# A change to a kernel

A Trainium2 kernel in raw Bass. Each change is traced through the code before it is run; then its result is given, and at the end why.

## The inputs

From the reference program:

~~~python
kernel_name = 'mk_gnn_resnorm_d2_gnn_r8_ab39b9'
~~~

The reference program's inputs, by name, type and shape:

~~~text
x: float32 [1024, 512]
src: int32 [16384]
dst: int32 [16384]
edge_weight: float32 [16384]
L0_gnn_W_gcn: float32 [2, 512, 512]
L0_gnn_b_gcn: float32 [2, 512]
L0_gnn_W_mlp: float32 [2, 512, 512]
L0_gnn_b_mlp: float32 [2, 512]
L1_gnn_W1: float32 [512, 512]
L1_gnn_b1: float32 [512]
L1_gnn_W2: float32 [512, 512]
L1_gnn_b2: float32 [512]
~~~

## The kernel

This version passes the check below. Parts that the changes do not touch are left out, as marked.

~~~python
from contextlib import ExitStack
import concourse.bass as bass
from concourse import mybir
F32 = mybir.dt.float32
F32R = mybir.dt.float32r
BF16 = mybir.dt.bfloat16
I32 = mybir.dt.int32
ALU = mybir.AluOpType
ACT = mybir.ActivationFunctionType
AX = mybir.AxisListType
P = 128
BANK = 512
SLOPE = 0.01
EPS = 1e-5
WINDOW = 12
REGION = 52
PITCH = 64
SLACK = 16
G = 16
R = 2
def gnn_resnorm(nc, x, src, dst, weight, wg, bg, wm, bm, w1, b1, w2, b2, out):
    N, D = x.shape
    E = src.shape[0]
    NB = N // P
    KD = D // P
    CH = E // P
    HALF = NB // 2
    COLS = NB * WINDOW
    NR = -(-(N - WINDOW + 1) // REGION)
    PER = E // N
    assert D == BANK and CH == P and N == 2 * BANK and NB == 8 and KD == 4 and CH * PER == N * PER * CH // N
    STEP = N // CH
    closing = [min(CH - 1, -(-(REGION * (r + 1) + SLACK) // STEP) - 1) for r in range(NR)]
# ... lines 34 to 36 left out
    AHEAD = 5
    LATE_END = NR - 1 - AHEAD
    BOUNDARIES = [(1, 4), (5, 8), (9, 12), (13, 14), (15, 16), (17, 19)]
# ... lines 40 to 45 left out
    NBATCH = len(BATCHES)
    batch_of = {b: n for n, (b, _) in enumerate(BATCHES)}
    with ExitStack() as ctx:
        start = (nc.sbuf_base + 31) // 32 * 32
        KB = 1024
        ADJ, ATH, B1, B2, WA, WB, SM = (start + k * KB for k in (0, 64, 96, 128, 160, 176, 192))
        SIZES = {F32: 4, F32R: 4, I32: 4, BF16: 2}
        cursor = {}
        def at(name, region, shape, dtype):
            size = SIZES[dtype]
            for n in shape[1:]:
                size *= n
            offset = cursor.get(region, region)
            cursor[region] = offset + (size + 31) // 32 * 32
            return nc.alloc_sbuf_tensor_at(name, shape, dtype, offset=offset)
        def again(region, skip=0):
            cursor[region] = region + skip
# ... lines 63 to 67 left out
        wgt_high = at("wgt_high", ATH, [P, KD, D], F32R)
        wgt_low = at("wgt_low", ATH, [P, KD, D], F32R)
        wm_high = at("wm_high", ATH, [P, KD, D], F32R)
        wm_raw = at("wm_raw", ATH, [P, KD, D], F32)
        cursor[ATH] -= 4 * KD * D
        wm_low = at("wm_low", ATH, [P, KD, D], F32R)
# ... lines 74 to 131 left out
        wm_next = at("wm_next", WB, [P, KD, D], F32)
# ... lines 133 to 135 left out
        ident = at("ident", SM, [P, P], F32)
# ... lines 137 to 147 left out
        LATE = cursor[SM]
# ... lines 149 to 153 left out
        HW = cursor[SM]
# ... lines 155 to 173 left out
        def columns(n):
            used[0] += n
            assert used[0] <= 200
            return small[:, used[0] - n:used[0]]
        deg, dinv, dis, power = columns(8), columns(8), columns(8), columns(8)
# ... lines 179 to 181 left out
        pidx, base_low, base_high, base = columns(1), columns(1), columns(1), columns(1)
        over_high, over_low, spill, off, off_sum = columns(1), columns(1), columns(1), columns(1), columns(1)
        ones_col = columns(1)
        bounds, jumps, jumped = columns(NR - 1), columns(NR - 1), columns(NR - 1)
        max_row = small[0:1, 199:200]
        psum = ctx.enter_context(nc.psum_tensor("psum", [P, 8, BANK], F32))
        flat = psum.rearrange("p b n -> p (b n)")
        FILL, WIDE = (5, 6, 7), (4, 5, 6, 7)
        ring = []
        fillers = {3: [("wgt0", 0, 1)], 7: [("wgt0", 1, 1), ("wgt0", 2, 1)],
                   15: [("wgt0", 3, 1)], 27: [("wc0", 0, 0), ("wc0", 0, 1)], 31: [("wc0", 1, 0), ("wc0", 1, 1)],
                   34: [("wc0", 2, 0)], 40: [("wc0", 2, 1), ("wc0", 3, 0)], 47: [("wc0", 3, 1), ("bias0", 0, 1)], 53: [("biasb0", 0, 1), ("wgt1", 0, 1)],
                   60: [("wgt1", 1, 1), ("wgt1", 2, 1)], 66: [("wgt1", 3, 1)], 73: [("bias1", 0, 1)],
                   79: [("biasb1", 0, 1), ("wc1", 0, 0)], 86: [("wc1", 0, 1)], 92: [("wc1", 1, 0)],
                   99: [("wc1", 1, 1)], 105: [("wc1", 2, 0)], 112: [("wc1", 2, 1)],
                   CH - 1: [("wc1", 3, 0), ("wc1", 3, 1)]}
        stops = sorted(set(closing) | set(fillers))
        filling = [(name, i) for c in sorted(fillers) for name, i, part in fillers[c] if part]
        loads = [0, 16, 28, 35, 41, 48, 61, 74, 80, 87, 93, 100, 106, 113]
        assert all(c - 1 in fillers for c in loads[1:])
        loads = dict(zip(loads, loads[1:] + [CH]))
        ring += [("prep", 0, 5), ("prep", 1, 6), ("prep", 2, 7), ("prep", 3, 4), ("prep", 4, 4), ("deg", 0, 4)]
        n_fill = [0]
        def in_ring(name, i, banks):
            ring.append((name, i, banks[n_fill[0] % len(banks)]))
            n_fill[0] += 1
        for name, i in filling:
            in_ring(name, i, FILL)
        for j in range(NB):
            in_ring("at", j, FILL)
        n_fill[0] = 0
# ... lines 213 to 222 left out
        def bank(name, i=0):
            return psum[:, place[(name, i)], :]
        def buffer_of(n):
            return max(0, n - 2) % 3
        def first_of(n):
            return BATCHES[n][0] if n < 3 else 0
        def copies(r):
            return sum(4 if q % 2 else 2 for q in range(r + 1))
        def ends_at(kind, b0, b1):
            if b0 > LATE_END:
                return late_ends[:, kind, :, b0 - LATE_END - 1:b1 - LATE_END, :]
            return bass.AP(tensor=(cnt if kind else adj), offset=REGION * (b0 + AHEAD) + WINDOW,
                           ap=[[NB * N, P], [N, NB], [REGION, b1 + 1 - b0], [1, WINDOW]])
        sem = lambda name: ctx.enter_context(nc.semaphore(name))
        dst_in, src_in, w_in = sem("dst_in"), sem("src_in"), sem("w_in")
        x_in, x_again_in = sem("x_in"), sem("x_again_in")
        wg_in, wm_in = sem("wg_in"), sem("wm_in")
        bg_in, bm_in, b1_in, b2_in = sem("bg_in"), sem("bm_in"), sem("b1_in"), sem("b2_in")
        w1_in, w2_in = sem("w1_in"), sem("w2_in")
        consts = sem("consts")
        prep = sem("prep")
        ident_ready = sem("ident_ready")
        edge_ready = sem("edge_ready")
        prep_done = sem("prep_done")
        low_high_ready, column_ready, weights_ready = sem("low_high_ready"), sem("column_ready"), sem("weights_ready")
        off_ready, spill_ready, flag_ready = sem("off_ready"), sem("spill_ready"), sem("flag_ready")
# ... lines 249 to 275 left out
        def deg_bank_free(eng):
            eng.wait_ge(deg_ready, 1)
        block = ctx.enter_context(nc.Block())
        @block.sync
        def _(sp):
            rows, by_k = "(c e) -> c e", "(k p) n -> p k n"
            sp.dma_start(dst_i[:], dst.rearrange(rows, e=P)).then_inc(dst_in, 16)
            sp.dma_start(src_i[:], src.rearrange(rows, e=P)).then_inc(src_in, 16)
            sp.dma_start(w_e[:], weight.rearrange(rows, e=P)).then_inc(w_in, 16)
            sp.dma_start(wg_raw[:], wg[0].rearrange(by_k, p=P)).then_inc(wg_in, 16)
            sp.dma_start(wm_raw[:], wm[0].rearrange(by_k, p=P)).then_inc(wm_in, 16)
            with nc.allow_non_contiguous_dma(reason="bias columns"):
                sp.dma_start(bg_raw[:], bg[0].rearrange("(k p) -> p k", p=P)).then_inc(bg_in, 16)
                sp.dma_start(b1_t, b1.rearrange("(k p) -> p k", p=P)).then_inc(b1_in, 16)
            sp.dma_start(bias_rows[2:3, :], bm[0:1, :]).then_inc(bm_in, 16)
            sp.wait_ge(done["wgt0"], KD)
            sp.dma_start(wg_raw[:], wg[1].rearrange(by_k, p=P)).then_inc(wg_in, 16)
            sp.dma_start(wm_next[:], wm[1].rearrange(by_k, p=P)).then_inc(wm_in, 16)
            sp.wait_ge(bg_split, 1)
            with nc.allow_non_contiguous_dma(reason="bias columns"):
                sp.dma_start(bg_raw[:], bg[1].rearrange("(k p) -> p k", p=P)).then_inc(bg_in, 16)
            sp.wait_ge(done["biasb0"], 1)
            sp.dma_start(bias_rows[2:3, :], bm[1:2, :]).then_inc(bm_in, 16)
            sp.wait_ge(done["biasb1"], 1)
            sp.dma_start(x_raw[:], x.rearrange(by_k, p=P)).then_inc(x_in, 16)
            sp.wait_ge(done["h1"], 2 * KD)
            sp.dma_start(xs[:], x.rearrange(by_k, p=P)).then_inc(x_again_in, 16)
            sp.wait_ge(done["h2"], NB)
            sp.dma_start(w1_raw[:], w1.rearrange(by_k, p=P)).then_inc(w1_in, 16)
            sp.dma_start(w2_raw[:], w2.rearrange(by_k, p=P)).then_inc(w2_in, 16)
            sp.wait_ge(taken["h2"], NB)
            sp.dma_start(bias_bc[:], b2.rearrange("(a n) -> a n", a=1).broadcast_to([P, D])).then_inc(b2_in, 16)
            for b in range(NB):
                sp.wait_ge(out_ready, b + 1)
                sp.dma_start(out[b * P:(b + 1) * P, :], xs[:, b, :]).then_inc(stored, 16)
            sp.wait_ge(stored, 16 * NB)
        @block.gpsimd
        def _(pool):
            loose = dict(allow_small_or_imprecise_dtypes=True)
            pool.iota(ramp[:], [[1, P]], base=0, channel_multiplier=0, **loose).then_inc(consts, 1)
            pool.iota(pidx, [[0, 1]], base=0, channel_multiplier=1, **loose).then_inc(consts, 1)
            pool.iota(base_low, [[0, 1]], base=-SLACK, channel_multiplier=STEP, **loose).then_inc(consts, 1)
            pool.iota(base_high, [[0, 1]], base=SLACK, channel_multiplier=STEP, **loose).then_inc(consts, 1)
            pool.iota(bounds, [[REGION, NR - 1]], base=REGION, channel_multiplier=0, **loose).then_inc(consts, 1)
            pool.memset(jumps[:, 0::2], float(2 * BANK - REGION)).then_inc(consts, 1)
            pool.memset(jumps[:, 1::2], float(-2 * BANK - REGION)).then_inc(consts, 1)
            pool.iota(ramp4[:], [[0, 4], [1, P]], base=0, channel_multiplier=0, **loose).then_inc(consts, 1)
            pool.memset(none[:], 0.0).then_inc(consts, 1)
            pool.memset(power, -0.5).then_inc(consts, 1)
            pool.memset(ones3[:], 1.0).then_inc(consts, 1)
            pool.memset(ones_col, 1.0).then_inc(consts, 1)
            def split_bg(l):
                pool.wait_ge(bg_in, 16 * (l + 1))
                if l == 1:
                    pool.wait_ge(done["bias0"], 1)
                pool.tensor_copy(bg_parts[:, :, 0], bg_raw[:]).then_inc(bg_high, 1)
                pool.wait_ge(bg_high, l + 1)
                pool.tensor_tensor(bg_parts[:, :, 1], bg_raw[:], bg_parts[:, :, 0].bitcast(F32),
                                   ALU.subtract).then_inc(bg_split, 1)
            def to_power(safe, res, count):
                pool.tensor_tensor(res, safe, power[:, 0:count], ALU.pow).then_inc(pow_ready, 1)
# ... lines 337 to 340 left out
            def add_loops(counts, read):
                diag = bass.AP(tensor=counts, offset=0, ap=[[NB * N, P], [N + P, NB], [1, P]])
                pool.tensor_tensor(diag, diag.bitcast(F32), ident[:].unsqueeze(1).broadcast_to([P, NB, P]),
                                   ALU.add).then_inc(diag_added, 1)
                pool.wait_ge(diag_added, 1)
                pool.tensor_tensor(cnt_sums[:], read[:, 0, :], read[:, 1, :], ALU.add).then_inc(sums_added, 1)
                for h in range(2, NB):
                    pool.wait_ge(sums_added, h - 1)
                    pool.tensor_tensor(cnt_sums[:], cnt_sums[:], read[:, h, :], ALU.add).then_inc(sums_added, 1)
# ... lines 350 to 359 left out
            def to_rstd(b, count):
                pool.wait_ge(var_ready, count)
                r = rstd[:, 2 * (b % 2):2 * (b % 2) + 2]
                pool.tensor_tensor(r[:, 1:2], r[:, 0:1], power[:, 0:1], ALU.pow).then_inc(rstd_ready, 1)
# ... lines 364 to 372 left out
        def _(act):
            def copy(dest, source, **kw):
                return act.activation(dest, source, ACT.Copy, **kw)
            act.wait_ge(prep_done, 1)
            copy(tables[:, 0:2].rearrange("p a c r -> p (a c) r"),
                 bank("prep", 0)[:, 0:2 * P].unsqueeze(2).broadcast_to([P, 2 * P, R]))\
                .then_inc(low_high_ready, 1)
            act.wait_ge(prep_done, 4)
            copy(tables[:, 2], bank("prep", 3)[:, 0:P].unsqueeze(2).broadcast_to([P, P, R])).then_inc(column_ready, 1)
            def split_wm(l):
                act.wait_ge(wm_in, 16 * (l + 1))
                if l == 1:
                    act.wait_ge(done["bias0"], 1)
                for k in range(KD):
                    copy(wm_high[:, k, :], (wm_next if l else wm_raw)[:, k, :]).then_inc(wm_high_ready, 1)
            def evacuate(r):
                d0 = REGION * r
                slot = psum[:, 2 * (r % 2):2 * (r % 2) + 2, :].rearrange("p k (h d) -> p k h d", d=PITCH)
                act.wait_ge(region_done, r + 1)
                if r % 2 == 0:
                    d1 = min(d0 + PITCH, N)
                else:
                    d1 = min(d0 + REGION, N)
                for n, (b0, b1) in enumerate(BOUNDARIES):
                    if b0 + AHEAD == r:
                        act.wait_ge(head_added, 2 * (n + 1))
                lead = WINDOW if r % 2 else 0
                copy(adj[:, :, d0 + lead:d1], slot[:, 0, :, lead:d1 - d0]).then_inc(evacuated, 1)
                copy(cnt[:, :, d0 + lead:d1], slot[:, 1, :, lead:d1 - d0]).then_inc(evacuated, 1)
                if r % 2:
                    last = min(r + 1, NR - 1)
                    for kind in range(2):
                        ends = bass.AP(tensor=psum, offset=(2 * (r % 2) + kind) * BANK,
                                       ap=[[8 * BANK, P], [PITCH, NB], [REGION, last + 1 - r], [1, WINDOW]])
                        copy(ends_at(kind, r, last), ends).then_inc(evacuated, 1)
            def upper_fill(name, i):
                act.wait_ge(done[name], i + 1)
                if name.startswith("biasb"):
                    if name == "biasb0":
                        copy(bias_t, bank(name)[:, 0:KD]).then_inc(taken[name], 1)
                    else:
                        copy(bias_bc[:], bank(name)).then_inc(taken[name], 1)
                elif name.startswith("bias"):
                    if name == "bias1":
                        act.wait_ge(done["biasb0"], 1)
                    copy(bias_rows[0:2, :], bank(name)[0:2, :]).then_inc(taken[name], 1)
                else:
                    dest = {"wgt0": wgt_high, "wgt1": wgt_high, "wc0": wca_high, "wc1": wcb_high}[name]
                    copy(dest[:, i, :], bank(name, i)).then_inc(high_made[name], 1)
            split_wm(0)
            for c in stops:
                if c in closing:
                    evacuate(closing.index(c))
                for name, i, part in fillers.get(c, []):
                    if part:
                        upper_fill(name, i)
                if c == 47:
                    split_wm(1)
            def upper_at(name, h, j):
                act.wait_ge(done[name], j + 1)
                if name == "at" and j == 0:
                    act.wait_ge(done["wc1"], KD)
                copy(at_high[:, h * HALF:(h + 1) * HALF, j * P:(j + 1) * P],
                     bank(name, j).rearrange("p (b n) -> p b n", b=HALF)).then_inc(high_made[name], 1)
            def upper_x(j):
                if j == 0:
                    act.wait_ge(x_in, 16)
                    act.wait_ge(dinv_ready, 1)
                copy(x_high[:, j, :], x_raw[:, j, :], scale=dinv[:, j:j + 1]).then_inc(x_high_made, 1)
# ... lines 442 to 454 left out
            def bias_row(n):
                act.wait_ge(taken["h1"], n + 1)
                act.activation(tmp[:, n % 3, :], tmp[:, n % 3, :], ACT.Identity,
                               bias=bias_t[:, n % KD:n % KD + 1]).then_inc(h1_biased, 1)
            def upper_row(n):
                h, f = divmod(n, KD)
                act.wait_ge(leaked, n + 1)
                copy(h1_high[:, f, h * BANK:(h + 1) * BANK], tmp[:, n % 3, :]).then_inc(row_high, 1)
# ... lines 463 to 498 left out
        def _(pe):
            order = {(name, i): n for n, (name, i, _) in enumerate(ring)}
            def claim(name, i=0):
                b = place[(name, i)]
                for other, k, c in reversed(ring[:order[(name, i)]]):
                    if c == b:
                        if other == "prep":
                            if k in (0, 3):
                                pe.wait_ge(low_high_ready if k == 0 else column_ready, 1)
                            elif k == 1:
                                pe.wait_ge(weights_ready, 3)
                            else:
                                pe.wait_ge(off_ready if k == 2 else flag_ready, 1)
                        elif other == "deg":
                            deg_bank_free(pe)
                        else:
                            pe.wait_ge(freed[other], k + 1)
                        break
                return psum[:, b, :]
            def turn(dest, blocks):
                for n, b in enumerate(blocks):
                    ins = pe.transpose(dest[:, n * P:(n + 1) * P], b, ident[:])
                return ins
            def split_product(dest, stationary, moving, first=True, end=True, ready=None):
                pairs = []
                for k, ((sh, sl), (mh, ml)) in enumerate(zip(stationary, moving)):
                    pairs += [(k, sh, mh)]
                    pairs += [(k, sl, mh)] if sl is not None else []
                    pairs += [(k, sh, ml)] if ml is not None else []
                seen = -1
                for n, (k, s, m) in enumerate(pairs):
                    if ready is not None and k != seen:
                        ready(k)
                        seen = k
                    ins = pe.matmul(dest, s, m, start=first and n == 0, stop=end and n == len(pairs) - 1,
                                    skip_group_check=True)
                return ins
            pe.wait_ge(ident_ready, 1)
            pe.wait_ge(edge_ready, 2)
            turn(bank("prep", 0), [lo_f[:], hi_f[:]]).then_inc(prep_done, 1)
            pe.wait_ge(w_in, 16)
            turn(bank("prep", 1), [w_e[:]]).then_inc(prep_done, 1)
            pe.wait_ge(edge_ready, 3)
            pe.transpose(bank("prep", 2)[0:1, 0:P], off, ident[:]).then_inc(prep_done, 1)
            pe.wait_ge(edge_ready, 4)
            turn(bank("prep", 3), [col_f[:]]).then_inc(prep_done, 1)
            most = max(n - c for c, n in loads.items())
            regs = [pe.alloc_register(f"off{j}") for j in range(2 * most)]
            offsets = {}
            def load_offsets(c0):
                turns = list(loads).index(c0) % 2
                own = regs[turns * most:turns * most + loads[c0] - c0]
                pe.load(own, off_row[0:1, c0:loads[c0]])
                for j, r in enumerate(own):
                    offsets[c0 + j] = pe.snap(r, min_val=0, max_val=2 * BANK + REGION - 1)
            def window(c, kind):
                return flat[:, bass.ds(offsets[c] + kind * BANK, BANK)]\
                    .rearrange("p (h d) -> p h d", d=PITCH)[:, :, 0:WINDOW]
# ... lines 557 to 569 left out
            def where(c):
                n = max(k for k, (b, _) in enumerate(BATCHES) if b <= c)
                return buffer_of(n), c - BATCHES[n][0] + first_of(n)
            def chunk(c):
                buf, own = where(c)
                stationary = sel[buf][:, own, :]
                for k in range(4):
                    moving = hot[buf][:, k, own, :].rearrange("p (h d) -> p h d", d=WINDOW)
                    ins = pe.matmul(window(c, 1 if k == 0 else 0), stationary, moving,
                                    start=False, stop=False, skip_group_check=True)
                return ins
            def degree(c):
                buf, own = where(c)
                return pe.matmul(bank("deg")[:, 0:3 * NB].rearrange("p (a h) -> p a h", a=3), sel[buf][:, own, :],
                                 hw[:, :, c, :],
                                 start=(c == 0), stop=(c == CH - 1), skip_group_check=True)
            def filler(name, i, part):
                b = bank(name, i) if name.startswith("wc") and part else claim(name, i)
                if name.startswith("wgt"):
                    l = int(name[-1])
                    if i == 0:
                        pe.wait_ge(wg_in, 16 * (l + 1))
                    ins = turn(b, [wg_raw[:, m, i * P:(i + 1) * P] for m in range(KD)])
                elif name.startswith("wc"):
                    l = int(name[-1])
                    s = slice(i * P, (i + 1) * P)
                    if i == 0 and part == 0:
                        pe.wait_ge(wm_low_ready, KD * (l + 1))
                        pe.wait_ge(low_made[f"wgt{l}"], KD)
                    ks = range(part * KD // 2, (part + 1) * KD // 2)
                    ins = split_product(b, [(wgt_high[:, k, s], wgt_low[:, k, s]) for k in ks],
                                        [(wm_high[:, k, :], wm_low[:, k, :]) for k in ks],
                                        first=(part == 0), end=(part == 1))
                elif name.startswith("biasb"):
                    l = int(name[-1])
                    pe.wait_ge(bm_in, 16 * (l + 1))
                    pe.wait_ge(taken[f"bias{l}"], 1)
                    if l == 0:
                        for f in range(KD):
                            ins = pe.matmul(b[:, f:f + 1], bias_rows[:, f * P:(f + 1) * P], ones3[:, 0:1],
                                            start=True, stop=True)
                    else:
                        ins = pe.matmul(b, ones3[:], bias_rows[:], start=True, stop=True)
                else:
                    l = int(name[-1])
                    pe.wait_ge(bg_split, l + 1)
                    pe.wait_ge(wm_low_ready, KD * (l + 1))
                    for k in range(KD):
                        for n, m in enumerate((wm_high, wm_low)):
                            ins = pe.matmul(b[0:2, :], bg_parts[:, k, :], m[:, k, :], start=(k == 0 and n == 0),
                                            stop=(k == KD - 1 and n == 1))
                if part:
                    ins.then_inc(done[name], 1)
            pe.wait_ge(consts, 12)
            pe.wait_ge(off_ready, 1)
            pe.wait_ge(column_ready, 1)
            load_offsets(0)
            LATE_HW = 35
            for c in range(CH):
                if c in batch_of:
                    pe.wait_ge(made, 5 * (batch_of[c] + 1))
# ... lines 631 to 634 left out
                if c in closing:
                    ins.then_inc(region_done, 1)
                if c >= LATE_HW:
                    ins = degree(c)
                    if c + 1 in batch_of:
                        ins.then_inc(batch_used, 1)
                    if c == CH - 1:
                        ins.then_inc(loop_done, 1)
                if c == LATE_HW - 1:
                    pe.wait_ge(flag_ready, 1)
                    pe.wait_ge(hw_made, 1)
                    for k in range(LATE_HW):
                        ins = degree(k)
                        if k + 1 in batch_of:
                            ins.then_inc(batch_used, 1)
                for name, i, part in fillers.get(c, []):
                    filler(name, i, part)
                if c + 1 in loads:
                    load_offsets(c + 1)
                if c == 27:
                    pe.wait_ge(spill_ready, 1)
                    b = claim("prep", 4)
                    pe.transpose(b[0:1, P:2 * P], base, ident[:])
                    pe.transpose(b[0:1, 0:P], spill, ident[:]).then_inc(prep_done, 1)
                if c == closing[5]:
                    uncovered = pe.value_load(flags[0:1, 0:1], min_val=0, max_val=1)
            with pe.If(uncovered > 0):
                pe.wait_ge(gen_ready, 1)
                for n, b in enumerate((dst_f, gen_src, w_e)):
                    ins = pe.transpose(psum[:, 0, n * P:(n + 1) * P], b[:], ident[:])
                ins.then_inc(gen_turned, 1)
                with pe.Fori(0, 2 * NB) as t:
                    with pe.Fori(0, CH) as c:
                        pe.wait_ge(gen_ready, t * CH + c + 2)
                        for kind in range(2):
                            ins = pe.matmul(psum[:, kind, :], gen_sel[:], gen_hot[:, kind, :], start=True, stop=True)
# ... lines 671 to 674 left out
            def turn_adjacency(name, h, j):
                if name == "at":
                    last = min(NR - 1, (P * (j + 1) - 1) // REGION)
                    pe.wait_ge(head_added, 2 * (1 + min(n for n, (_, b1) in enumerate(BOUNDARIES) if b1 >= last)))
                turn(claim(name, j), [adj[:, hb, j * P:(j + 1) * P] for hb in range(h * HALF, (h + 1) * HALF)])\
                    .then_inc(done[name], 1)
            def at_parts(h, j):
                s, c = slice(h * HALF, (h + 1) * HALF), slice(j * P, (j + 1) * P)
                return at_high[:, s, c], at_low[:, s, c]
            def spread(name, h, scales):
                b = claim(name, h)
                for n in range(HALF):
                    hb = h * HALF + n
                    ins = pe.matmul(b[:, n * P:(n + 1) * P], scales[:, hb:hb + 1].broadcast_to([P, P]), ident[:],
                                    start=True, stop=True)
                ins.then_inc(done[name], 1)
# ... lines 691 to 710 left out
            for f in range(KD):
                s = slice(f * P, (f + 1) * P)
                split_product(claim("g1_b", f), [(x_high[:, j, s], x_low[:, j, s]) for j in range(NB)],
                              [at_parts(1, j) for j in range(NB)],
                              ready=(lambda j: pe.wait_ge(low_made["at_b"], j + 1)) if f == 0 else None)\
                    .then_inc(done["g1_b"], 1)
            pe.wait_ge(sums_added, NB - 1)
# ... lines 718 to 721 left out
            def feature_rows(name, wh, wl, gh, gl, ready):
                for n in range(2 * KD):
                    h, f = divmod(n, KD)
                    s, c = slice(f * P, (f + 1) * P), slice(h * BANK, (h + 1) * BANK)
                    split_product(claim(name, n), [(wh[:, k, s], wl[:, k, s]) for k in range(KD)],
                                  [(gh[:, k, c], gl[:, k, c]) for k in range(KD)],
                                  ready=ready(h) if f == 0 else None).then_inc(done[name], 1)
            def node_rows(name, hh, hl, wh, wl, rows):
                for i in range(NB):
                    s = slice(i * P, (i + 1) * P)
                    split_product(claim(name, i), [(hh[:, k, s], hl[:, k, s]) for k in range(KD)],
                                  [(wh[:, k, :], wl[:, k, :]) for k in range(KD)],
                                  ready=(lambda k: pe.wait_ge(row_low, rows + KD * (i // HALF) + k + 1))
                                  if i % HALF == 0 else None).then_inc(done[name], 1)
            pe.wait_ge(low_made["wc0"], KD)
            feature_rows("h1", wca_high, wca_low, g1_high, g1_low,
                         lambda h: lambda k: pe.wait_ge(low_made["g1_b" if h else "g1_a"], k + 1))
            pe.wait_ge(low_made["wc1"], KD)
            node_rows("y1", h1_high, h1_low, wcb_high, wcb_low, 0)
            pe.wait_ge(pow_ready, 2)
            for h in range(2):
                spread("disb", h, dis)
            for i in range(NB):
                s = slice(i * P, (i + 1) * P)
                split_product(claim("h2", i), [(at_high[:, i, j * P:(j + 1) * P], at_low[:, i, j * P:(j + 1) * P])
                                               for j in range(NB)],
                              [(y1_high[:, j, :], y1_low[:, j, :]) for j in range(NB)],
                              ready=(lambda j: pe.wait_ge(low_made["y1"], j + 1)) if i == 0 else None)\
                    .then_inc(done["h2"], 1)
            def gather_rows(exact):
# ... lines 752 to 765 left out
            def sum_rows(exact):
                for i in range(NB):
                    s = slice(i * P, (i + 1) * P)
                    if exact:
                        ops = [(cnt[:, j, s], None) for j in range(NB)], \
                              [(y3_high[:, j, :], y3_low[:, j, :]) for j in range(NB)]
                    else:
                        ops = [(cnt_all[:, j, s], None) for j in range(NB)], \
                              [(y3_high[:, j, :].bitcast(F32), y3_low[:, j, :].bitcast(F32)) for j in range(NB)]
                    split_product(claim("h4", i), *ops,
                                  ready=(lambda j: pe.wait_ge(low_made["y3"], j + 1)) if i == 0 else None)\
                        .then_inc(done["h4"], 1)
# ... lines 778 to 791 left out
        def _(dve):
            steps = {"prep": 0, "norm": 0}
            def then(ins):
                steps["prep"] += 1
                ins.then_inc(prep, 1)
                return steps["prep"]
            def after(count):
                dve.wait_ge(prep, count)
# ... lines 800 to 821 left out
            after(b)
            dve.tensor_tensor(off, off_sum, base, ALU.add).then_inc(edge_ready, 1)
            after(a)
            dve.wait_ge(edge_ready, 2)
            dve.scalar_tensor_tensor(out=col_f[:], in0=hi_f[:], scalar=float(WINDOW), in1=rel_f[:],
                                     op0=ALU.mult, op1=ALU.add).then_inc(edge_ready, 1)
            dve.wait_ge(prep_done, 2)
            wt = bank("prep", 1)[:, 0:P]
            twice = lambda t: t.unsqueeze(2).broadcast_to([P, P, R])
            a = then(dve.tensor_copy(tables[:, 3], twice(wt)))
            after(a)
            a = then(dve.tensor_tensor(w_rest[:], wt, tables[:, 3, :, 0], ALU.subtract))
            dve.wait_ge(prep_done, 3)
            dve.tensor_copy(off_row[:], bank("prep", 2)[0:1, 0:P]).then_inc(off_ready, 1)
            after(a)
            a = then(dve.tensor_copy(tables[:, 4], twice(w_rest[:])))
            after(a)
            dve.tensor_tensor(tables[:, 5], twice(w_rest[:]), tables[:, 4], ALU.subtract).then_inc(weights_ready, 3)
            def make(n, k):
                b, count = BATCHES[n]
                buf, own = buffer_of(n), first_of(n)
                pairs = lambda t: t.rearrange("p c (w r) -> p c w r", r=R)
                column = lambda t, width: tables[:, t, b:b + count, :].unsqueeze(2)\
                    .broadcast_to([P, count, width // R, R])
                counting = lambda width: pairs(ramp4[:, 0:1, 0:width].broadcast_to([P, count, width]))
                sums = lambda kind: pairs(hot[buf][:, kind, own:own + count, :])
                if k == 0:
                    if n >= 5:
                        dve.wait_ge(batch_used, n - 2)
                    ins = dve.tensor_tensor(pairs(sel[buf][:, own:own + count, :]), counting(P), column(0, P),
                                            ALU.is_equal)
                elif k == 1:
                    ins = dve.tensor_tensor(sums(0), counting(COLS), column(2, COLS), ALU.is_equal)
                else:
                    dve.wait_ge(made, 5 * n + 2)
                    ins = dve.tensor_tensor(sums(k - 1), sums(0), column(k + 1, COLS), ALU.mult)
                ins.then_inc(made, 1)
            def make_hw():
                pairs = lambda t: t.rearrange("p c (w r) -> p c w r", r=R)
                column = lambda t: tables[:, t].unsqueeze(2).broadcast_to([P, CH, NB // R, R])
                term = lambda n: pairs(hw[:, n])
                a = then(dve.tensor_tensor(term(2), pairs(ramp4[:, 0:1, 0:NB].broadcast_to([P, CH, NB])), column(1),
                                           ALU.is_equal))
                after(a)
                then(dve.tensor_tensor(term(0), term(2), column(3), ALU.mult))
                b = then(dve.tensor_tensor(term(1), term(2), column(4), ALU.mult))
                after(b)
                dve.tensor_tensor(term(2), term(2), column(5), ALU.mult).then_inc(hw_made, 1)
            def check_windows():
                a = then(dve.tensor_reduce(over_high, rel_f[:], AX.X, ALU.max))
                b = then(dve.tensor_reduce(over_low, rel_f[:], AX.X, ALU.min))
                after(a)
                a = then(dve.tensor_scalar(over_high, over_high, float(1 - WINDOW), None, ALU.add))
                after(a)
                dve.scalar_tensor_tensor(out=spill, in0=over_low, scalar=-1.0, in1=over_high,
                                         op0=ALU.mult, op1=ALU.max).then_inc(spill_ready, 1)
            def take_flag():
                dve.wait_ge(prep_done, 5)
                b = then(dve.tensor_copy(base_row[:], bank("prep", 4)[0:1, P:2 * P]))
                a = then(dve.tensor_copy(step_row[:, P - 1:P], bank("prep", 4)[0:1, 0:1]))
                after(b)
                b = then(dve.tensor_tensor(step_row[:, 0:P - 1], base_row[:, 1:P], base_row[:, 0:P - 1], ALU.subtract))
                after(a)
                after(b)
                a = then(dve.tensor_scalar(step_row[:, 0:P - 1], step_row[:, 0:P - 1], float(-WINDOW), None, ALU.add))
                after(a)
                a = then(dve.tensor_tensor(step_row[:], step_row[:], bank("prep", 4)[0:1, 0:P], ALU.max))
                after(a)
                a = then(dve.tensor_reduce(max_row, step_row[:], AX.X, ALU.max))
                after(a)
                dve.tensor_scalar(flags[0:1, 0:1], max_row, 0.0, None, ALU.is_gt).then_inc(flag_ready, 1)
            dve.wait_ge(consts, 8)
            dve.wait_ge(low_high_ready, 1)
# ... lines 895 to 899 left out
            def add_ends(n):
                b0, b1 = BOUNDARIES[n]
                dve.wait_ge(evacuated, copies(b1))
                for kind, sums in enumerate((adj, cnt)):
                    into = bass.AP(tensor=sums, offset=REGION * b0,
                                   ap=[[NB * N, P], [N, NB], [REGION, b1 + 1 - b0], [1, WINDOW]])
                    ends = ends_at(kind, b0, b1)
                    if kind:
                        dve.tensor_tensor(into, into.bitcast(F32), ends.bitcast(F32), ALU.add).then_inc(head_added, 1)
                    else:
                        dve.tensor_tensor(into, into, ends, ALU.add).then_inc(head_added, 1)
            def lower(name, i, dest, tile, high, scale=1.0):
                dve.wait_ge(high_made[name], i + 1)
                dve.scalar_tensor_tensor(out=dest, in0=tile, scalar=scale, in1=high.bitcast(F32),
                                         op0=ALU.mult, op1=ALU.subtract).then_inc(low_made[name], 1)
            def lower_fill(name, i):
                parts = {"wgt0": (wgt_high, wgt_low), "wgt1": (wgt_high, wgt_low), "wc0": (wca_high, wca_low),
                         "wc1": (wcb_high, wcb_low)}
                if name in parts:
                    high, low = parts[name]
                    lower(name, i, low[:, i, :], bank(name, i), high[:, i, :])
            def lower_wm(l):
                for k in range(KD):
                    dve.wait_ge(wm_high_ready, KD * l + k + 1)
                    dve.tensor_tensor(wm_low[:, k, :], (wm_next if l else wm_raw)[:, k, :],
                                      wm_high[:, k, :].bitcast(F32), ALU.subtract).then_inc(wm_low_ready, 1)
            def make_all(n):
                for k in range(5):
                    make(n, k)
            make_all(1)
            make_all(2)
            for i in range(3):
                lower_fill("wgt0", i)
            make_all(3)
            lower_wm(0)
            lower_fill("wgt0", 3)
            check_windows()
            make_all(4)
            lower_fill("wc0", 0)
            dve.wait_ge(spill_ready, 1)
            make_hw()
            take_flag()
            lower_fill("wc0", 1)
            make_all(5)
            lower_fill("wc0", 2)
            add_ends(0)
            lower_fill("wc0", 3)
            make_all(6)
            lower_fill("wgt1", 0)
            lower_wm(1)
            add_ends(1)
            make(7, 0)
            lower_fill("wgt1", 1)
            lower_fill("wgt1", 2)
            for k in range(1, 5):
                make(7, k)
            lower_fill("wgt1", 3)
            make_all(8)
            add_ends(2)
            lower_fill("wc1", 0)
            make_all(9)
            lower_fill("wc1", 1)
            uncovered = dve.value_load(flags[0:1, 0:1], min_val=0, max_val=1)
            add_ends(3)
            add_ends(4)
            lower_fill("wc1", 2)
            def step(ins):
                steps["norm"] += 1
                ins.then_inc(norm, 1)
                dve.wait_ge(norm, steps["norm"])
            dve.wait_ge(loop_done, 1)
            step(dve.tensor_reduce(deg, bank("deg")[:, 0:3 * NB].rearrange("p (a h) -> p h a", a=3), AX.X, ALU.add))
            step(dve.tensor_scalar(deg_pos, deg, 0.0, None, ALU.is_gt))
            dve.tensor_scalar(deg_safe, deg, 1.2e-38, None, ALU.max).then_inc(deg_ready, 1)
            add_ends(5)
            with dve.If(uncovered > 0):
# ... lines 976 to 1014 left out
            def lower_at(name, h, j):
                s, c = slice(h * HALF, (h + 1) * HALF), slice(j * P, (j + 1) * P)
                lower(name, j, at_low[:, s, c], bank(name, j).rearrange("p (b n) -> p b n", b=HALF), at_high[:, s, c])
            def lower_x(j):
                dve.wait_ge(x_high_made, j + 1)
                dve.scalar_tensor_tensor(out=x_low[:, j, :], in0=x_raw[:, j, :], scalar=dinv[:, j:j + 1],
                                         in1=x_high[:, j, :].bitcast(F32), op0=ALU.mult, op1=ALU.subtract)\
                    .then_inc(x_low_made, 1)
# ... lines 1023 to 1044 left out
            def scale_row(name, n):
                r = rows[0]
                rows[0] += 1
                h = n // KD
                dve.wait_ge(done[name], n + 1)
                if r >= 3:
                    dve.wait_ge(row_low, r - 2)
                dve.tensor_tensor(tmp[:, r % 3, :], bank(name, n), col_scale[:, h * BANK:(h + 1) * BANK],
                                  ALU.mult).then_inc(taken[name], 1)
            def lower_row(dest, high, n):
                r = rows[1]
                rows[1] += 1
                h, f = divmod(n, KD)
                c = slice(h * BANK, (h + 1) * BANK)
                dve.wait_ge(row_high, r + 1)
                dve.tensor_tensor(dest[:, f, c], tmp[:, r % 3, :], high[:, f, c].bitcast(F32),
                                  ALU.subtract).then_inc(row_low, 1)
            dve.wait_ge(taken["dinvb"], 2)
            def leak_row(n):
                row = tmp[:, n % 3, :]
                dve.wait_ge(h1_biased, n + 1)
                dve.scalar_tensor_tensor(out=row, in0=row, scalar=SLOPE, in1=row, op0=ALU.mult,
                                         op1=ALU.max).then_inc(leaked, 1)
# ... lines 1068 to 1079 left out
            def moments(b, z):
                st, mv = stats[:, 6 * (b % 2):6 * (b % 2) + 6], mean_var[:, 2 * (b % 2):2 * (b % 2) + 2]
                step(dve.bn_stats(st, z))
                step(dve.bn_aggr(mv, st))
                dve.tensor_scalar(rstd[:, 2 * (b % 2):2 * (b % 2) + 1], mv[:, 1:2], EPS, None, ALU.add)\
                    .then_inc(var_ready, 1)
            def normalize(b, z, count):
                dve.wait_ge(rstd_ready, count)
                return dve.tensor_scalar(xs[:, b, :], z, mean_var[:, 2 * (b % 2):2 * (b % 2) + 1],
                                         rstd[:, 2 * (b % 2) + 1:2 * (b % 2) + 2], ALU.subtract, ALU.mult)
            def shift_of(b):
                dve.wait_ge(rstd_ready, b + 1)
                if b >= 2:
                    dve.wait_ge(x1_ready, b - 1)
                dve.scalar_tensor_tensor(out=shift[:, b % 2:b % 2 + 1], in0=mean_var[:, 2 * (b % 2):2 * (b % 2) + 1],
                                         scalar=-1.0, in1=rstd[:, 2 * (b % 2) + 1:2 * (b % 2) + 2],
                                         op0=ALU.mult, op1=ALU.mult).then_inc(shift_ready, 1)
            def z_of(b):
                return tmp[:, b % 3, :]
            def lower_x1(b):
                dve.wait_ge(x1_high_made, b + 1)
                dve.scalar_tensor_tensor(out=x1_low[:, b, :], in0=xs[:, b, :], scalar=dis[:, b:b + 1],
                                         in1=x1_high[:, b, :].bitcast(F32), op0=ALU.mult, op1=ALU.subtract)\
                    .then_inc(x1_low_made, 1)
# ... lines 1104 to 1123 left out
            def lower_w(high_sem, low_sem, raw, high, low):
                for k in range(KD):
                    dve.wait_ge(high_sem, k + 1)
                    dve.tensor_tensor(low[:, k, :], raw[:, k, :], high[:, k, :].bitcast(F32),
                                      ALU.subtract).then_inc(low_sem, 1)
# ... lines 1129 to 1151 left out
INPUTS = ["x", "src", "dst", "edge_weight", "L0_gnn_W_gcn", "L0_gnn_b_gcn", "L0_gnn_W_mlp", "L0_gnn_b_mlp",
          "L1_gnn_W1", "L1_gnn_b1", "L1_gnn_W2", "L1_gnn_b2"]
def kernel(**inputs):
# ... lines 1155 to 1159 left out
    for name in INPUTS:
        a = np.ascontiguousarray(inputs[name])
        arrays[f"in_{name}"] = a
        args.append(nc.dram_tensor(f"in_{name}", a.shape, mybir.dt.from_np(a.dtype), kind="ExternalInput").ap())
    out = nc.dram_tensor("out", inputs["x"].shape, F32, kind="ExternalOutput").ap()
# ... lines 1165 to 1168 left out
~~~

## The check

Each version is built for the chip and then run in the instruction-level simulator with its race detector on. The run must end, and the outputs must be finite and agree with the reference within bounds. A version can fail by a data race, a semaphore race, a deadlock, NaN or inf, wrong values, a read of memory that it has not written, or a refusal by the build. The simulator fills memory that was never written with NaN and refuses most reads of bytes that still belong to an earlier tile. The race detector takes semaphore waits and drains, with what follows from them, as order. Queue order serves between TensorE's matmuls and transposes, except in the row-tile case below; on another engine it does not order a compute instruction's write after an earlier compute instruction's read, whatever the distance. It also counts as data races, when nothing orders them, two engines on one PSUM bank and 32-partition quadrant, reads included; two matmuls from different row tiles of one tiling mode into one bank and quadrant; and two Pool instructions in which different Q7 cores both read or both write the same 16 partitions, the cores being counted from each operand's start partition. A wait on an engine's compute instruction covers its earlier compute instructions. Most reads of SBUF or PSUM bytes last written under another tensor's name are refused, padding included.

## Change 1, to the kernel above

~~~diff
--- before.py
+++ after.py
@@ -188,19 +188,19 @@
         flat = psum.rearrange("p b n -> p (b n)")
         FILL, WIDE = (5, 6, 7), (4, 5, 6, 7)
         ring = []
-        fillers = {3: [("wgt0", 0, 1)], 7: [("wgt0", 1, 1), ("wgt0", 2, 1)],
-                   15: [("wgt0", 3, 1)], 27: [("wc0", 0, 0), ("wc0", 0, 1)], 31: [("wc0", 1, 0), ("wc0", 1, 1)],
-                   34: [("wc0", 2, 0)], 40: [("wc0", 2, 1), ("wc0", 3, 0)], 47: [("wc0", 3, 1), ("bias0", 0, 1)], 53: [("biasb0", 0, 1), ("wgt1", 0, 1)],
-                   60: [("wgt1", 1, 1), ("wgt1", 2, 1)], 66: [("wgt1", 3, 1)], 73: [("bias1", 0, 1)],
-                   79: [("biasb1", 0, 1), ("wc1", 0, 0)], 86: [("wc1", 0, 1)], 92: [("wc1", 1, 0)],
-                   99: [("wc1", 1, 1)], 105: [("wc1", 2, 0)], 112: [("wc1", 2, 1)],
-                   CH - 1: [("wc1", 3, 0), ("wc1", 3, 1)]}
+        fillers = {3: [("wgt0", 0, 0, KD)], 7: [("wgt0", 1, 0, KD), ("wgt0", 2, 0, KD)], 15: [("wgt0", 3, 0, KD)],
+                   27: [("wc0", 0, 0, KD)], 31: [("wc0", 1, 0, KD), ("prep", 4, 0, KD)], 34: [("wc0", 2, 0, 2)],
+                   40: [("wc0", 2, 2, KD), ("wc0", 3, 0, 2)], 47: [("wc0", 3, 2, KD), ("bias0", 0, 0, KD)],
+                   53: [("biasb0", 0, 0, KD), ("wgt1", 0, 0, KD), ("wgt1", 1, 0, KD)],
+                   60: [("wgt1", 2, 0, KD), ("wgt1", 3, 0, KD)], 66: [("bias1", 0, 0, KD)],
+                   73: [("biasb1", 0, 0, KD), ("wc1", 0, 0, 2)], 79: [("wc1", 0, 2, KD)], 86: [("wc1", 1, 0, 2)],
+                   92: [("wc1", 1, 2, KD)], 99: [("wc1", 2, 0, 2)], 105: [("wc1", 2, 2, 3)], 112: [("wc1", 2, 3, KD)],
+                   CH - 1: [("wc1", 3, 0, KD)]}
         stops = sorted(set(closing) | set(fillers))
-        filling = [(name, i) for c in sorted(fillers) for name, i, part in fillers[c] if part]
-        loads = [0, 16, 28, 35, 41, 48, 61, 74, 80, 87, 93, 100, 106, 113]
-        assert all(c - 1 in fillers for c in loads[1:])
+        filling = [(name, i) for c in sorted(fillers) for name, i, k0, k1 in fillers[c] if k1 == KD]
+        loads = [0, 16, 28, 35, 41, 48, 54, 61, 67, 74, 80, 87, 93, 100, 106, 113, 121]
         loads = dict(zip(loads, loads[1:] + [CH]))
-        ring += [("prep", 0, 5), ("prep", 1, 6), ("prep", 2, 7), ("prep", 3, 4), ("prep", 4, 4), ("deg", 0, 4)]
+        ring += [("prep", 0, 5), ("prep", 1, 6), ("prep", 2, 7), ("prep", 3, 4), ("deg", 0, 4)]
         n_fill = [0]
         def in_ring(name, i, banks):
             ring.append((name, i, banks[n_fill[0] % len(banks)]))
@@ -236,7 +236,7 @@
         sem = lambda name: ctx.enter_context(nc.semaphore(name))
         dst_in, src_in, w_in = sem("dst_in"), sem("src_in"), sem("w_in")
         x_in, x_again_in = sem("x_in"), sem("x_again_in")
-        wg_in, wm_in = sem("wg_in"), sem("wm_in")
+        wg_in, wm_in, wm_next_in = sem("wg_in"), sem("wm_in"), sem("wm_next_in")
         bg_in, bm_in, b1_in, b2_in = sem("bg_in"), sem("bm_in"), sem("b1_in"), sem("b2_in")
         w1_in, w2_in = sem("w1_in"), sem("w2_in")
         consts = sem("consts")
@@ -290,7 +290,7 @@
             sp.dma_start(bias_rows[2:3, :], bm[0:1, :]).then_inc(bm_in, 16)
             sp.wait_ge(done["wgt0"], KD)
             sp.dma_start(wg_raw[:], wg[1].rearrange(by_k, p=P)).then_inc(wg_in, 16)
-            sp.dma_start(wm_next[:], wm[1].rearrange(by_k, p=P)).then_inc(wm_in, 16)
+            sp.dma_start(wm_next[:], wm[1].rearrange(by_k, p=P)).then_inc(wm_next_in, 16)
             sp.wait_ge(bg_split, 1)
             with nc.allow_non_contiguous_dma(reason="bias columns"):
                 sp.dma_start(bg_raw[:], bg[1].rearrange("(k p) -> p k", p=P)).then_inc(bg_in, 16)
@@ -380,7 +380,7 @@
             act.wait_ge(prep_done, 4)
             copy(tables[:, 2], bank("prep", 3)[:, 0:P].unsqueeze(2).broadcast_to([P, P, R])).then_inc(column_ready, 1)
             def split_wm(l):
-                act.wait_ge(wm_in, 16 * (l + 1))
+                act.wait_ge(wm_next_in if l else wm_in, 16)
                 if l == 1:
                     act.wait_ge(done["bias0"], 1)
                 for k in range(KD):
@@ -419,12 +419,13 @@
                 else:
                     dest = {"wgt0": wgt_high, "wgt1": wgt_high, "wc0": wca_high, "wc1": wcb_high}[name]
                     copy(dest[:, i, :], bank(name, i)).then_inc(high_made[name], 1)
-            split_wm(0)
             for c in stops:
                 if c in closing:
                     evacuate(closing.index(c))
-                for name, i, part in fillers.get(c, []):
-                    if part:
+                if c == closing[1]:
+                    split_wm(0)
+                for name, i, k0, k1 in fillers.get(c, []):
+                    if k1 == KD and name != "prep":
                         upper_fill(name, i)
                 if c == 47:
                     split_wm(1)
@@ -583,8 +584,13 @@
                 return pe.matmul(bank("deg")[:, 0:3 * NB].rearrange("p (a h) -> p a h", a=3), sel[buf][:, own, :],
                                  hw[:, :, c, :],
                                  start=(c == 0), stop=(c == CH - 1), skip_group_check=True)
-            def filler(name, i, part):
-                b = bank(name, i) if name.startswith("wc") and part else claim(name, i)
+            def filler(name, i, k0, k1):
+                b = claim(name, i) if k0 == 0 else bank(name, i)
+                if name == "prep":
+                    pe.wait_ge(spill_ready, 1)
+                    pe.transpose(b[0:1, P:2 * P], base, ident[:])
+                    pe.transpose(b[0:1, 0:P], spill, ident[:]).then_inc(prep_done, 1)
+                    return
                 if name.startswith("wgt"):
                     l = int(name[-1])
                     if i == 0:
@@ -593,13 +599,12 @@
                 elif name.startswith("wc"):
                     l = int(name[-1])
                     s = slice(i * P, (i + 1) * P)
-                    if i == 0 and part == 0:
+                    if i == 0 and k0 == 0:
                         pe.wait_ge(wm_low_ready, KD * (l + 1))
                         pe.wait_ge(low_made[f"wgt{l}"], KD)
-                    ks = range(part * KD // 2, (part + 1) * KD // 2)
-                    ins = split_product(b, [(wgt_high[:, k, s], wgt_low[:, k, s]) for k in ks],
-                                        [(wm_high[:, k, :], wm_low[:, k, :]) for k in ks],
-                                        first=(part == 0), end=(part == 1))
+                    ins = split_product(b, [(wgt_high[:, k, s], wgt_low[:, k, s]) for k in range(k0, k1)],
+                                        [(wm_high[:, k, :], wm_low[:, k, :]) for k in range(k0, k1)],
+                                        first=(k0 == 0), end=(k1 == KD))
                 elif name.startswith("biasb"):
                     l = int(name[-1])
                     pe.wait_ge(bm_in, 16 * (l + 1))
@@ -618,7 +623,7 @@
                         for n, m in enumerate((wm_high, wm_low)):
                             ins = pe.matmul(b[0:2, :], bg_parts[:, k, :], m[:, k, :], start=(k == 0 and n == 0),
                                             stop=(k == KD - 1 and n == 1))
-                if part:
+                if k1 == KD:
                     ins.then_inc(done[name], 1)
             pe.wait_ge(consts, 12)
             pe.wait_ge(off_ready, 1)
@@ -641,22 +646,17 @@
                     if c == CH - 1:
                         ins.then_inc(loop_done, 1)
                 if c == LATE_HW - 1:
-                    pe.wait_ge(flag_ready, 1)
                     pe.wait_ge(hw_made, 1)
                     for k in range(LATE_HW):
                         ins = degree(k)
                         if k + 1 in batch_of:
                             ins.then_inc(batch_used, 1)
-                for name, i, part in fillers.get(c, []):
-                    filler(name, i, part)
+                for name, i, k0, k1 in fillers.get(c, []):
+                    filler(name, i, k0, k1)
                 if c + 1 in loads:
                     load_offsets(c + 1)
-                if c == 27:
-                    pe.wait_ge(spill_ready, 1)
-                    b = claim("prep", 4)
-                    pe.transpose(b[0:1, P:2 * P], base, ident[:])
-                    pe.transpose(b[0:1, 0:P], spill, ident[:]).then_inc(prep_done, 1)
-                if c == closing[5]:
+                if c == closing[8]:
+                    pe.wait_ge(flag_ready, 1)
                     uncovered = pe.value_load(flags[0:1, 0:1], min_val=0, max_val=1)
             with pe.If(uncovered > 0):
                 pe.wait_ge(gen_ready, 1)
@@ -928,36 +928,40 @@
                     make(n, k)
             make_all(1)
             make_all(2)
-            for i in range(3):
-                lower_fill("wgt0", i)
-            make_all(3)
+            make(3, 0)
+            lower_fill("wgt0", 0)
+            for k in range(1, 5):
+                make(3, k)
+            lower_fill("wgt0", 1)
+            lower_fill("wgt0", 2)
             lower_wm(0)
             lower_fill("wgt0", 3)
+            make_all(4)
             check_windows()
-            make_all(4)
-            lower_fill("wc0", 0)
             dve.wait_ge(spill_ready, 1)
             make_hw()
+            lower_fill("wc0", 0)
             take_flag()
+            make_all(5)
             lower_fill("wc0", 1)
-            make_all(5)
             lower_fill("wc0", 2)
             add_ends(0)
+            make_all(6)
             lower_fill("wc0", 3)
-            make_all(6)
-            lower_fill("wgt1", 0)
             lower_wm(1)
+            for i in range(2):
+                lower_fill("wgt1", i)
+            make_all(7)
+            for i in range(2, KD):
+                lower_fill("wgt1", i)
             add_ends(1)
-            make(7, 0)
-            lower_fill("wgt1", 1)
-            lower_fill("wgt1", 2)
-            for k in range(1, 5):
-                make(7, k)
-            lower_fill("wgt1", 3)
             make_all(8)
+            make(9, 0)
+            make(9, 1)
             add_ends(2)
+            for k in range(2, 5):
+                make(9, k)
             lower_fill("wc1", 0)
-            make_all(9)
             lower_fill("wc1", 1)
             uncovered = dve.value_load(flags[0:1, 0:1], min_val=0, max_val=1)
             add_ends(3)
~~~

### Trace

**Step 1: the diff, hunk by hunk.**
- Filler tuples become `(name, i, k0, k1)`. `("prep", 4)` becomes a filler at c=31, wgt1/bias1/biasb1/wc1 move earlier, `loads` gains 54, 67 and 121, and the bank-4 entry `("prep", 4, 4)` leaves `ring`.
- A new semaphore `wm_next_in` serves the second wm DMA and `split_wm(1)`.
- ACT runs `split_wm(0)` at stop `closing[1]` and skips `prep` fillers.
- PE `filler` takes a k range and contains the prep-4 transposes.
- The wait on `flag_ready` moves from c=34 to `closing[8]`.
- DVE order changes: batch 3 is interleaved, `make_hw` precedes `lower_fill("wc0", 0)`, and batches 5, 6, 7 and 9 move against the lowers and `add_ends`.

**Step 2: numbers.**
STEP=8 and NR=20. `closing` = 8, 14, 21, 27, 34, 40, 47, 53, 60, 66, 73, 79, 86, 92, 99, 105, 112, 118, 125, 127. So `closing[1]`=14 and `closing[8]`=60, both in `stops`.

**Step 3: banks.**
`filling` has 21 entries over banks 5, 6, 7:
- wgt0 0..3 → 5, 6, 7, 5
- wc0 0, 1 → 6, 7
- prep4 → 5
- wc0 2, 3 → 6, 7
- bias0 → 5, biasb0 → 6
- wgt1 0..3 → 7, 5, 6, 7
- bias1 → 5, biasb1 → 6
- wc1 0..3 → 7, 5, 6, 7
- at 0 → 5

Does every claim wait on the true predecessor?
- prep4 finds wgt0 3 and waits for `freed` 4.
- bias0 finds `("prep", 4)`, which is neither 0, 3 nor 1, so the `else` gives `flag_ready`. `take_flag` raises it after its last PSUM read.
- wgt1 1 waits for bias0, wgt1 3 for wgt1 0, bias1 for wgt1 1 and wc1 3 for wc1 0.

Split fillers claim only at `k0 == 0`, and their claim order matches the ring. The rest of the ring is partly left out, but `claim` searches it generically.

**Step 4: bank 4 without the `flag_ready` wait.**
Can degree(0), `start=True`, hit a reader of bank 4? The predecessor is now prep 3, read by the ACT copy that raises `column_ready`. PE runs `pe.wait_ge(column_ready, 1)` before the loop. `hw_made` is still awaited. Closed.

**Step 5: split accumulations.**
wc1 2 runs k 0..1 at c=99, k=2 at 105 and k=3 at 112. `start` is set only in the first, and `done` only rises at `k1 == KD`. Between them PE writes banks 0–4 only, so bank 6 keeps its written bits. The Trainium skill's PSUM page ties the clearing to the bank and quadrants written.

**Step 6: wm semaphores.**
ACT now waits for `wm_in` after stop 8, while SP may issue the second load after `done["wgt0"]`. Could that second load meet a wait for 16? It raises `wm_next_in`, so each semaphore has one DMA. wm_low shares bytes with wm_raw. `lower_wm(0)` waits for ACT's copy of slice k, then reads raw k in the instruction that writes low k, so no slice is read under the wrong name. For l=1, ACT waits for `done["bias0"]`, after all wc0 and bias0 reads by PE.

**Step 7: deadlock, first trips.**
The passing version lowered wgt0 0..2 (c=7) before batch 3 and wgt0 3 (c=15) before batch 4. Hence batch 3 starts after 7 and batch 4 after 15.
- New: `make(3, 0)`, lower wgt0 0 (c=3), rest of batch 3, lowers 1 and 2 (c=7).
- `lower_wm(0)` then needs ACT past `region_done` 2, which is PE at c=14 using at most batches 0..3. They are made.
- wgt0 3 at c=15 likewise.

No cycle.

**Step 8: middle trips.**
- `make_hw` needs only `spill_ready`.
- wc0 0 at c=27 needs `wm_low_ready` 4 and `low_made` 4, both already given.
- `take_flag` needs prep_done 5 at c=31. Batch 5 starts after 31, because the old order lowered wc0 1 before it. prep4 waits for `spill_ready`, already given.
- `make_all(5)` needs batch_used 3. PE gives it at c=34, after `hw_made`. Nothing before that needs lower wc0 1.
- wc0 2 at 34 needs freed wc0 1, and wc0 3 at 40 needs 2; both lowers are reachable.
- `add_ends(0)` needs `copies(4)`=14, given at c=34. ACT needs head_added 2 only at evacuate(6), c=47.
- `make_all(6)` needs batch_used 4, from the catch-up loop.

**Step 9: late trips.**
- bias0 at 47 needs `flag_ready`, given before `make_all(5)`.
- wgt1 0 and 1 are at c=53. `make_all(7)` needs batch_used 5. Batch 7 starts after 60 by the old order, which lowered wgt1 2 first.
- wgt1 3 at 60 needs freed wgt1 1, lowered before `make_all(7)`.
- `add_ends(1)` needs evacuate(8), c=60. ACT needs its head_added 4 at c=73.
- bias1 at 66 needs `wm_low_ready` 8, given. wc1 0 at 73 needs `low_made["wgt1"]` 4, given before `add_ends(1)`.
- Batch 8 was made after wgt1 3 (c=66), so it starts later. `make(9, 0)` needs batch_used 7, the end of batch 6. PE can reach it.
- `add_ends(2)` needs evacuate(12), c=86, and batch 9 starts after 86.
- `add_ends(3)` needs 99, `add_ends(4)` 112. ACT needs head_added 6 at 99 and 8 at 125.

No cycle.

**Step 10: reused batch buffers and early hw.**
Batch 6 takes buffer 1 from batch 3 with `batch_used` 4. Batch 9 takes it from batch 6 with 7. `degree` comes after `chunk`, so its increment covers both. `make(9, 2)` waits for `made` 47, given by `make(9, 1)`.
hw may share bytes with preparation tiles; that layout is left out. DVE has, through wgt0 3 at c=15, waited past PE's preparation transposes and ACT's table copies. `check_windows` is followed by its `spill_ready` wait.
`make(3, 0)` comes earlier, but batch 0 needs the column table, so preparation is behind it.

**Step 11: x_raw load.**
It waits for `done["biasb1"]`, now at c=73 instead of 79. PE had then passed wgt1, bias1 (with `wm_low_ready` 8) and biasb1 in both versions, so staging tiles are finished. The address of x_raw is left out.

**Step 12: flags and registers.**
PE's load at c=60 follows `flag_ready`. DVE's own `value_load` has no direct wait. It follows lower wc1 1, whose chain ACT → PE passed PE's `flag_ready` wait at bias0. Closed.
Gaps in `loads` are 16, 12, 7, 6, ..., 8, 7, so `most` stays 16 and 32 registers are allocated. Each key c+1 is reached by the loop, including 121, so every offset exists before its window. One semaphore more is small growth.

**Step 13: weighing.**
No fault found. The riskiest new access is the prep-4 transpose into bank 5 and its DVE reads. `freed["wgt0"]` ≥ 4 closes it in front, and the `flag_ready` wait in bias0's claim behind. The remaining doubt is in the left-out layout and batch table. The forecast is a pass.

Verdict before the run: it passes the check (chance of passing: 84 in 100).

### Result

The version passed the check. It also gave the right result on a Trainium2 chip.

## Why change 1 passed

A near version failed with a semaphore race:

~~~text
SemaphoreRace: SP (I-144) increments semaphore 106:wm_in from 16 to 32 and is not ordered after Activation (I-318)'s wait for it >= 16, which can be met by SP (I-138) (incremented it to 16) and also by this update: on hardware the wait may pass after either.
~~~

From that version to this one:

~~~diff
--- before.py
+++ after.py
@@ -237,5 +237,5 @@
         dst_in, src_in, w_in = sem("dst_in"), sem("src_in"), sem("w_in")
         x_in, x_again_in = sem("x_in"), sem("x_again_in")
-        wg_in, wm_in = sem("wg_in"), sem("wm_in")
+        wg_in, wm_in, wm_next_in = sem("wg_in"), sem("wm_in"), sem("wm_next_in")
         bg_in, bm_in, b1_in, b2_in = sem("bg_in"), sem("bm_in"), sem("b1_in"), sem("b2_in")
         w1_in, w2_in = sem("w1_in"), sem("w2_in")
@@ -291,5 +291,5 @@
             sp.wait_ge(done["wgt0"], KD)
             sp.dma_start(wg_raw[:], wg[1].rearrange(by_k, p=P)).then_inc(wg_in, 16)
-            sp.dma_start(wm_next[:], wm[1].rearrange(by_k, p=P)).then_inc(wm_in, 16)
+            sp.dma_start(wm_next[:], wm[1].rearrange(by_k, p=P)).then_inc(wm_next_in, 16)
             sp.wait_ge(bg_split, 1)
             with nc.allow_non_contiguous_dma(reason="bias columns"):
@@ -381,5 +381,5 @@
             copy(tables[:, 2], bank("prep", 3)[:, 0:P].unsqueeze(2).broadcast_to([P, P, R])).then_inc(column_ready, 1)
             def split_wm(l):
-                act.wait_ge(wm_in, 16 * (l + 1))
+                act.wait_ge(wm_next_in if l else wm_in, 16)
                 if l == 1:
                     act.wait_ge(done["bias0"], 1)
~~~

The easiest place to break was the layer-0 wm load. In the kernel before the change, ACT ran `split_wm(0)` ahead of its first filler copy. SP's `sp.wait_ge(done["wgt0"], KD)` needs wgt0 3, whose claim of bank 5 waits for wgt0 0 to be freed. That likely follows ACT's copy, and so its `wm_in` wait (the freed mapping is left out).

The change moves `split_wm(0)` behind `closing[1]`, c=14. ACT then copies wgt0 0, 1 and 2 first. PE can finish wgt0 3 at c=15 and release SP while ACT has not passed its wait.

The near version still used `wm_in` for both loads. Its message names exactly that: SP (I-144) raises 16 to 32, unordered after Activation (I-318)'s wait for 16. Here `.then_inc(wm_next_in, 16)` and `act.wait_ge(wm_next_in if l else wm_in, 16)` give each semaphore one DMA and one value.

The deciding rule lies behind the message: an increment that could also meet a wait must be ordered after it, or after the increments that the wait counted. The Trainium skill's DMA page adds that two DMAs in flight on one semaphore can pass a wait before the earlier has landed. Stale wm data on a chip in the near version: not run. The passing version gave the right result on a chip.

The trace in hindsight. The forecast was right. Step 6 decided it: it asked whether the second load could meet the wait for 16 and closed this with `wm_next_in`. It did not name the order lost when `split_wm(0)` moved behind the wgt0 copies. Recounted: the 20 `closing` values, the 21 ring fillers and their banks, `copies(4)` = 14, `made` 47, `batch_used` 4 and 7, and the 16-entry register group all agree. Steps 7 to 10 infer batch starts and the hw layout from the old order, since `BATCHES` and the layout are left out; step 11 rests on an unprinted x_raw address. The pass settles those doubts for the checker, and the chip gave the right result.

To carry over. When a wait on a semaphore shared by two DMAs moves later in its engine's program, check whether the second DMA's issue is still ordered after that wait, or after the first DMA's completion. If it is ordered after neither and the wait counts only the first DMA, restore one of these orders, give each load its own semaphore, or wait for both increments.
